# A change to a kernel

A Trainium2 kernel in raw Bass. Each change is traced through the code before it is run; then its result is given, and at the end why.

## The kernel

This version passes the check below. Parts that the changes do not touch are left out, as marked.

~~~python
import concourse.bass as bass
from concourse import mybir
from contextlib import ExitStack
import math
def flamingo_block(nc, x, ctx, xT, cT, wt, wzT, wpT, wg, aT, bT, wq, keysT, norms, out):
    f32 = mybir.dt.float32
    f32r = mybir.dt.float32r
    ALU = mybir.AluOpType
    ACT = mybir.ActivationFunctionType
    NB, T, P, D = x.shape
    C = T * P
    HALF = 512
    NH = D // HALF
# ... lines 14 to 18 left out
    KD = D // P
    KN = NN // P
    KH = KD // 2
# ... lines 22 to 28 left out
    USES = T * NH
    N_LOTS = KD + KN * NH
    with ExitStack() as stack:
        def sb(name, shape, dt=f32):
            return stack.enter_context(nc.sbuf_tensor(name, shape, dt))
# ... lines 34 to 38 left out
        def sem(name):
            return stack.enter_context(nc.semaphore(name))
# ... lines 41 to 43 left out
        with nc.sbuf_tensor("xT_first", [P, KD, C], f32) as xT_first, nc.sbuf_tensor("cT_first", [P, KD, C], f32) as cT_first:
            pass
        B_hi, B_lo, B_raw = split("B", [P, KN, D])
        Wp_hi, Wp_lo, Wp_raw = split("Wp", [P, T, C])
        Wu_hi, Wu_lo = sb("Wu_hi", [P, T, C], f32r), sb("Wu_lo", [P, T, C], f32r)
        Wg_sb = sb("Wg_sb", [P, T, C])
        x_sb, c_sb = sb("x_sb", [P, T, D]), [sb(f"c_sb{i}", [P, T, D]) for i in range(2)]
        c_hi, c_lo = sb("c_hi", [P, T, D], f32r), sb("c_lo", [P, T, D], f32r)
        xT_hi, xT_lo, xT_raw = split("xT", [P, KD, C])
        cT_hi, cT_lo, cT_raw = split("cT", [P, KD, C])
# ... lines 54 to 57 left out
        M_hi, M_lo = sb("M_hi", [P, T, C], f32r), sb("M_lo", [P, T, C], f32r)
        cb_sb, products = sb("cb_sb", [P, C]), sb("products", [P, T, C])
# ... lines 60 to 68 left out
        x_st, x_mv = sb("x_st", [P, T, NH * 6]), sb("x_mv", [P, T, 2])
        x_ve, x_rs, neg_x = sb("x_ve", [P, T]), sb("x_rs", [P, T]), sb("neg_x", [P, T])
        c_sum, beta = sb("c_sum", [P, T]), sb("beta", [P, T])
        u_st, u_mv, neg_u = sb("u_st", [P, T, NH * 6]), sb("u_mv", [P, T, 2]), sb("neg_u", [P, T])
# ... lines 73 to 92 left out
            h, i = divmod(j - KD, KN)
            cols = slice(h * HALF, (h + 1) * HALF)
            return B_hi[:, i, cols], B_lo[:, i, cols], B_raw[:, i, cols]
        z_ps = [stack.enter_context(nc.psum_tensor(f"z_ps{i}", [P, HALF], f32)) for i in range(2)]
# ... lines 97 to 105 stand in the diff
        x_in, c_in, xT_in, cT_in = sems("x_in", T), sems("c_in", 2 * T), sems("xT_in", NH), sems("cT_in", NH)
        first_xT_in, first_cT_in = sems("first_xT_in", NH), sems("first_cT_in", NH)
        norms_in, wt_in, wz_in, wq_in, keys_in, wp_in, wg_in = (
            sem("norms_in"), sem("wt_in"), sem("wz_in"), sem("wq_in"), sem("keys_in"), sem("wp_in"), sem("wg_in"))
# ... lines 110 to 122 left out
        gram_done, cb_done, cb_s, M_fixed, M_hi_s, M_lo_s = (
            sem("gram_done"), sem("cb_done"), sem("cb_s"), sem("M_fixed"), sem("M_hi_s"), sem("M_lo_s"))
        u_done, u_mean, u_copied, u_stats = sem("u_done"), sem("u_mean"), sem("u_copied"), sem("u_stats")
        n_done, mean_sum, mean_read, att_rows, u_rows = (
            sem("n_done"), sem("mean_sum"), sem("mean_read"), sem("att_rows"), sem("u_rows"))
# ... lines 128 to 130 left out
        hT_done, hT_hi_s, hT_lo_s = sem("hT_done"), sem("hT_hi_s"), sem("hT_lo_s")
        z_done, max_done, exp_done, zg_done = sem("z_done"), sem("max_done"), sem("exp_done"), sem("zg_done")
        zT_done, zT_hi_s, zT_lo_s = sem("zT_done"), sem("zT_hi_s"), sem("zT_lo_s")
        out_done, out_added = sem("out_done"), sem("out_added")
# ... lines 135 to 137 left out
        def per_tile(n, t):
            return T * n + t + 1
        def from_second(n, t):
            return T * (n - 1) + t + 1
        def from_third(n, h):
            return NH * (n - 2) + h + 1
        def per_use(n, k):
            return USES * n + k + 1
        def half_of(h):
            return slice(h * KH, (h + 1) * KH)
        def use(k):
            t, h = divmod(k, NH)
# ... lines 150 to 152 left out
        def u_uses(n):
            return [NH * t + h for t in u_tiles(n) for h in range(NH)]
        def u_tile(n, t):
            return per_tile(n, list(u_tiles(n)).index(t))
# ... lines 157 to 167 stand in the diff
            return a.rearrange("p (c j) -> p j c", c=P)
        @block.sync
        def _(sp):
            def load_transposes(n):
                for h in range(NH):
                    if n >= 2 and h == 0:
                        sp.wait_ge(gram_done, per_tile(n - 1, T - 1))
                    sp.dma_start(xT_raw[:, half_of(h), :], xT[n][:, half_of(h), :]).then_inc(xT_in[h], 16)
                    sp.dma_start(cT_raw[:, half_of(h), :], cT[n][:, half_of(h), :]).then_inc(cT_in[h], 16)
            def load_first_transposes():
                for h in range(NH):
# ... lines 179 to 185 left out
            def load_c(n):
                for t in range(T):
                    if n > 1 and turned_h(n - 2):
                        sp.wait_ge(hT_done, per_use(n - 2, NH * t + 1))
                    elif n > 1:
                        sp.wait_ge(w_done, per_tile(n - 2, t))
                    sp.dma_start(c_sb[n % 2][:, t, :], ctx[n, t]).then_inc(c_in[n % 2 * T + t], 16)
            def load_first_c():
                for h in range(NH):
# ... lines 195 to 200 left out
            def store(n, t):
                sp.wait_ge(out_added, per_use(n, NH * t + NH - 1))
# ... lines 203 to 212 left out
            for j in range(KD, KD + KN):
                load_lot(j)
            load_x(1)
            for j in range(KD + KN, N_LOTS):
# ... lines 217 to 225 stand in the diff
                elif n > 1:
                    sp.wait_ge(zT_done, per_tile(n - 1, T - 1))
                sp.dma_start(z_turned, z_rows[t]).then_inc(z_back[t], 16)
            def write_w(t, n):
                sp.wait_ge(w_done, per_tile(n, t))
                sp.dma_start(w_scratch[t], uw[n % 2][:, t, :].rearrange("p (i d) -> p i d", i=4)).then_inc(w_out[t], 16)
            def read_w(t, n):
                sp.wait_ge(w_out[t], 16 * (n - 1))
                sp.dma_start(c_sb[n % 2][:, t, :], w_rows[t]).then_inc(w_back[t], 16)
            load_transposes(2)
            load_x(2)
            load_c(3)
            for t in range(T):
                store(0, t)
            for b in range(1, NB - 1):
# ... lines 241 to 260 stand in the diff
                sp.wait_ge(out_added, per_use(NB - 1, k))
                sp.dma_start(out[NB - 1, t][:, cols], uw[(NB - 1) % 2][:, t, cols]).then_inc(stored[t], 16)
            for t in range(T):
                sp.wait_ge(stored[t], 16 * (NB - 1 + NH))
        @block.gpsimd
        def _(pool):
# ... lines 267 to 278 left out
            def pieces():
                return [slice(i * HALF, (i + 1) * HALF) for i in range(NH)]
            def transposes_low(h, n, hi, lo, came, hi_s, lo_s):
                pool.wait_ge(hi_s, from_third(n, h))
                for i in range(2):
                    chunks = slice(h * KH + 2 * i, h * KH + 2 * i + 2)
# ... lines 285 to 291 left out
            def xT_low(h, n):
                transposes_low(h, n, xT_hi, xT_lo, xT_raw, xT_hi_s, xT_lo_s)
            def cT_low(h, n):
                transposes_low(h, n, cT_hi, cT_lo, cT_raw, cT_hi_s, cT_lo_s)
# ... lines 296 to 314 left out
            def x_root(n):
                pool.wait_ge(x_var, n + 1)
                pool.tensor_tensor(x_rs[:, :], x_ve[:, :], minus_half[:, :], ALU.pow).then_inc(x_rstd, 1)
            def y_root(n):
                pool.wait_ge(y_var, n + 1)
                pool.tensor_tensor(y_rs[:, :], y_ve[:, :], minus_half[:, :], ALU.pow).then_inc(y_rstd, 1)
            def w_root(n):
# ... lines 322 to 324 left out
                if n > 1:
                    pool.wait_ge(zg_done, per_tile(n - 1, T - 1))
                pool.tensor_tensor(w_rs[:, :], w_ve[:, :], minus_half[:, :], ALU.pow).then_inc(w_rstd, 1)
            x_root(0)
# ... lines 329 to 331 left out
            y_root(0)
            pool.wait_ge(w_done, per_tile(0, T - 1))
            for j in range(KH + 1, KD):
# ... lines 335 to 341 left out
            x_root(1)
            x_add(1)
            y_root(1)
            pool.wait_ge(w_done, per_tile(1, T - 1))
            xT_low(0, 2)
            cT_low(0, 2)
            xT_low(1, 2)
            w_root(1)
            cT_low(1, 2)
            x_root(2)
            c_low(2)
# ... lines 353 to 373 stand in the diff
            act.dma_start(wz_sb, wzT).then_inc(wz_in, 16)
            act.dma_start(wq_sb, wq).then_inc(wq_in, 16)
            act.dma_start(keys_sb, keysT).then_inc(keys_in, 16)
            act.dma_start(norms_sb[:, :], norms).then_inc(norms_in, 16)
# ... lines 378 to 383 left out
            def c_high(t, n):
# ... lines 385 to 387 left out
                elif n > 1:
                    act.wait_ge(u_done, per_use(n - 1, USES - 1))
                if n == 0:
                    for h in range(NH):
# ... lines 392 to 396 left out
            def cb_copy(n):
                act.wait_ge(cb_done, n + 1)
                if n > 0:
                    act.wait_ge(M_fixed, per_tile(n - 1, T - 1))
                act.activation(cb_sb[:, :], cb_space(n), ACT.Copy).then_inc(cb_s, 1)
# ... lines 402 to 405 left out
                                   bias=u_mv[:, t, 1:2]).then_inc(u_rows, 1)
            def M_high(n):
                act.wait_ge(x_rstd, n + 1)
                for t in range(T):
# ... lines 410 to 418 stand in the diff
                            act.wait_ge(stored[t], 16 * (n - 1))
                    act.activation(uw[n % 2][:, t, cols], w_ps[k][:, :], ACT.Identity,
                                   bias=neg_u[:, t:t + 1]).then_inc(u_copied, 1)
            def w_square(n, tiles=range(T)):
                for t in tiles:
                    act.wait_ge(w_done, per_tile(n, t))
                    unused = (zT_hi, zT_lo)[t][:, :, :].rearrange("p t n -> p (t n)")
                    squares = unused if n == 0 else stage[:, 0:D]
                    if n > 0:
                        act.wait_ge(w_squared, per_tile(n, t) - 1)
                    act.activation(squares, uw[n % 2][:, t, :], ACT.Square, scale=1.0 / math.sqrt(D),
                                   accum_out=w_sq[:, t:t + 1]).then_inc(w_squared, 1)
            def hT_high(t, n):
                for g in range(2):
                    act.wait_ge(hT_done, per_use(n, 2 * t + g))
                    act.activation(hT_hi[:, t, g * HALF:(g + 1) * HALF], t_ps[g][:, :],
                                   ACT.Copy).then_inc(hT_hi_s, 1)
# ... lines 436 to 444 left out
            def residual(n):
                act.wait_ge(kappa_done, per_tile(n, T - 1))
                act.wait_ge(w_squared, per_tile(n, T - 1))
                act.wait_ge(hT_done, per_use(n, USES - 1))
# ... lines 449 to 451 left out
            def scale_ctx(n):
                act.wait_ge(beta_done, n + 1)
                if n == 0:
                    act.wait_ge(u_done, per_use(0, USES - 1))
                else:
                    act.wait_ge(c_lo_s, from_second(n, T - 1))
# ... lines 458 to 460 left out
            def exps(t, n):
                act.wait_ge(max_done, per_tile(n, t))
                act.activation(gate_space(t, n)[0], sc[:, :], ACT.Exp, bias=neg_max[:, 0:1]).then_inc(exp_done, 1)
            def zT_high(t, n):
                act.wait_ge(zT_done, per_tile(n, t))
                act.activation(zT_hi[:, t, :], t_ps[0][:, :], ACT.Copy).then_inc(zT_hi_s, 1)
# ... lines 467 to 470 left out
            act.activation(Wu_first[:, :, :], z_ps[0][:, :].rearrange("p (t c) -> p t c", t=T), ACT.Copy).then_inc(wu_s, 1)
# ... lines 472 to 477 left out
            cb_copy(0)
# ... lines 479 to 481 left out
            u_copy(0)
# ... lines 483 to 485 left out
            act.activation(A_hi[:, :, NN:ZC], t_ps[0][:, :].rearrange("p (k e) -> p k e", k=KD),
# ... lines 487 to 490 left out
            hT_high(0, 0)
            w_square(0)
            hT_high(1, 0)
            for j in range(KD + KN, KD + KN + 2):
                lot_high(j)
            u_copy(1)
# ... lines 497 to 500 left out
            exps(0, 0)
            offsets(0)
            scale_ctx(1)
            exps(1, 0)
            zT_high(0, 0)
            cb_copy(1)
            M_high(1)
            u_variance(1)
            zT_high(1, 0)
# ... lines 510 to 513 left out
            hT_high(0, 1)
            cT_high(1, 2)
            w_square(1)
            hT_high(1, 1)
            offsets(1)
            def transposes_high(n):
                for h in range(NH):
                    xT_high(h, n)
                    cT_high(h, n)
            for b in range(1, NB - 1):
                m = b + 1
                if b == 1:
                    for t in range(T):
                        c_high(t, m)
                    residual(b)
# ... lines 529 to 560 stand in the diff
            exps(1, NB - 1)
            zT_high(1, NB - 1)
        @block.vector
        def _(dve):
# ... lines 565 to 574 left out
            def x_plus_ctx(n):
                dve.wait_ge(c_lo_s, from_second(n, T - 1))
# ... lines 577 to 580 left out
            def x_row_stats(t, n):
                dve.wait_ge(x_in[t], 16 * (n + 1))
                for h in range(NH):
# ... lines 584 to 591 left out
            def x_stats(n):
                for t in range(T):
                    x_row_stats(t, n)
                x_moments(n)
# ... lines 596 to 601 left out
            def gram_fix(n):
                dve.wait_ge(cb_s, n + 1)
                settle()
                for t in range(T):
                    dve.wait_ge(gram_done, per_tile(n, t))
                    dve.scalar_tensor_tensor(gram_bank(n, t)[:, 0:C], cb_sb[:, :], neg_x[:, t:t + 1], gram_bank(n, t)[:, 0:C],
                                             ALU.mult, ALU.add).then_inc(M_fixed, 1)
            def M_low(n):
                for t in range(T):
# ... lines 611 to 618 stand in the diff
                        step(dve.bn_stats(u_st[:, t, 6 * h:6 * h + 6], w_ps[k][:, :]))
                    settle()
                    instruction = dve.bn_aggr(u_mv[:, t, :], u_st[:, t, :])
                    instruction.then_inc(u_stats, 1)
                    dve.wait_ge(u_stats, u_tile(n, t))
                    dve.tensor_scalar(neg_u[:, t:t + 1], u_mv[:, t, 0:1], -1.0, None, ALU.mult).then_inc(u_mean, 1)
            def att_reduce(n):
# ... lines 626 to 628 left out
                for t in range(T):
                    rows = n_bank(n)[:, t * C:(t + 1) * C]
                    last = dve.tensor_tensor_reduce(out=rows, in0=rows, in1=Wg_sb[:, t, :], scale=1.0, scalar=0.0,
                                                    op0=ALU.mult, op1=ALU.add, accum_out=att_var[:, t:t + 1])
                    last.then_inc(att_rows, 1)
            def group_deviation(n):
                dve.wait_ge(mean_sum, n + 1)
                dve.tensor_tensor(u_dev[:, :], u_mv[:, :, 0], t_ps[1][:, 0:T], ALU.subtract).then_inc(mean_read, 1)
# ... lines 637 to 641 left out
            def slopes(n, meanwhile=None):
                dve.wait_ge(va_sum, n + 1)
                dve.tensor_copy(va[:, :], t_ps[1][:, 0:2 * T]).then_inc(va_read, 1)
                dve.wait_ge(va_read, n + 1)
                step(dve.scalar_tensor_tensor(a2[:, :], va[:, 0:T], float(GROUP * GROUP), va[:, 0:T],
                                              ALU.mult, ALU.mult))
                step(dve.scalar_tensor_tensor(att[:, :], va[:, 0:T], float(GROUP), gnw_t[:, :],
                                              ALU.mult, ALU.mult))
                settle()
                for t in range(T):
                    last = dve.tensor_scalar(y_ve[:, t:t + 1], a2[:, t:t + 1], va[:, T + t:T + t + 1], EPS,
                                             ALU.mult, ALU.add)
                last.then_inc(y_var, 1)
                if meanwhile:
                    meanwhile()
                dve.wait_ge(y_rstd, n + 1)
                step(dve.tensor_tensor(slope[:, :], att[:, :], y_rs[:, :], ALU.mult))
                settle()
            def first_w(k):
                t, g = divmod(k, NH)
                rows, sums = (parts(a[0][:, t, :])[:, g * KH:(g + 1) * KH, :] for a in (uw, c_sb))
                dve.wait_ge(u_copied, per_use(0, NH * t + NH - 1))
                dve.wait_ge(xt_done, per_tile(0, t))
                dve.scalar_tensor_tensor(rows, rows, slope[:, t:t + 1], sums, ALU.mult, ALU.add).then_inc(
                                             w_done if k % NH == NH - 1 else w_half, 1)
            def w_tiles(n):
                for t in range(T):
                    dve.wait_ge(u_copied, u_use(n, NH * t + NH - 1))
# ... lines 670 to 672 left out
            def hT_low(t, n, halves=range(2)):
                for g in halves:
                    at = (slice(None), t, slice(g * HALF, (g + 1) * HALF))
                    dve.wait_ge(hT_hi_s, per_use(n, 2 * t + g))
                    dve.tensor_tensor(hT_lo[at], t_ps[g][:, :], hT_hi[at].bitcast(f32),
                                      ALU.subtract).then_inc(hT_lo_s, 1)
            def hT_turn(t, n):
                dve.wait_ge(w_back[t], 16 * (n - 1))
                rows = c_sb[n % 2][:, t, :].rearrange("p (g c j) -> p g j c", g=4, c=32)
                for g in range(NH):
# ... lines 683 to 689 stand in the diff
                                  rows[:, :, g * 4:g * 4 + 4, :]).then_inc(hT_done, 1)
                hT_low(t, n)
# ... lines 692 to 703 stand in the diff
                                  ALU.subtract).then_inc(zT_lo_s, 1)
            def gate(t, n):
                banks = z_banks(t, n)
                ex, g_rec = gate_space(t, n)
# ... lines 708 to 722 left out
                                              accum_out=g_sum[:, :]))
                settle()
                step(dve.reciprocal(g_rec, g_sum[:, :]))
                settle()
# ... lines 727 to 733 stand in the diff
                for i, (e, k) in enumerate(((0, E0), (E0, E1))):
                    last = dve.scalar_tensor_tensor(
                        zg_sb[:, e * RANK:(e + k) * RANK].rearrange("p (e r) -> p e r", r=RANK),
                        banks[i][:, 0:k * RANK].rearrange("p (e r) -> p e r", r=RANK), g_scale[:, :],
                        eg[:, e:e + k].unsqueeze(2).to_broadcast([P, k, RANK]), ALU.mult, ALU.mult)
                last.then_inc(zg_done, 1)
            def add_out(k, n):
                t, cols = use(k)
                dve.wait_ge(res_done, per_tile(n, t))
                dve.wait_ge(out_done, per_use(n, k))
                dve.scalar_tensor_tensor(uw[n % 2][:, t, cols], w_ps[k][:, :], tg2[:, 0:1], uw[n % 2][:, t, cols],
                                         ALU.mult, ALU.add).then_inc(out_added, 1)
# ... lines 746 to 750 left out
            x_stats(0)
# ... lines 752 to 761 left out
            u_statistics(0)
# ... lines 763 to 769 left out
            dve.tensor_tensor(A_lo[:, :, NN:ZC], t_ps[0][:, :].rearrange("p (k e) -> p k e", k=KD),
# ... lines 771 to 776 left out
            slopes(0, two_lots)
            for k in range(NH * T - 1):
                first_w(k)
            hT_low(0, 0, (0,))
            first_w(NH * T - 1)
            hT_low(0, 0, (1,))
            lot_low(4)
            u_statistics(1)
            hT_low(1, 0)
            x_row_stats(0, 1)
            gate(0, 0)
# ... lines 788 to 790 left out
            gate(1, 0)
            zT_low(0, 0)
# ... lines 793 to 796 left out
            zT_low(1, 0)
            slopes(1)
            w_tiles(1)
            add_out(0, 0)
            add_out(1, 0)
            hT_low(0, 1)
            add_out(2, 0)
            add_out(3, 0)
            x_stats(2)
            hT_low(1, 1)
# ... lines 807 to 843 stand in the diff
            add_out(0, NB - 1)
            zT_low(1, NB - 1)
            for k in range(1, USES):
                add_out(k, NB - 1)
        @block.tensor
        def _(pe):
            def whole_gram(n, between={}):
# ... lines 851 to 853 left out
                else:
                    pe.wait_ge(zg_done, per_tile(0, 0))
                for t in range(T):
                    for k in range(KD):
                        if k % KH == 0 and t == 0:
                            pe.wait_ge((first_xT_in, xT_in)[n][k // KH], 16)
                            pe.wait_ge((first_cT_in, cT_in)[n][k // KH], 16)
                        last = pe.matmul(gram_bank(n, t)[:, 0:C], rows[:, k, t * P:(t + 1) * P], columns[:, k, :],
                                         start=(k == 0), stop=(k == KD - 1))
# ... lines 863 to 873 stand in the diff
                            pe.wait_ge(xT_lo_s, from_third(n, k // KH))
                            pe.wait_ge(cT_lo_s, from_third(n, k // KH))
                        for a, c in ((xT_hi, cT_hi), (xT_hi, cT_lo), (xT_lo, cT_hi)):
# ... lines 877 to 887 stand in the diff
                    last = pe.transpose(cb_space(n)[:, t * P:(t + 1) * P], c_sum[:, t:t + 1].to_broadcast([P, P]),
                                        ident[:, :])
                last.then_inc(cb_done, 1)
            def first_u():
                pe.wait_ge(wu_s, 1)
                for k in range(USES):
# ... lines 894 to 896 left out
                    for c in range(T):
                        last = pe.matmul(w_ps[k][:, :], Wu_first[:, c, t * P:(t + 1) * P], c_sb[0][:, c, cols],
                                         start=(c == 0), stop=(c == T - 1))
                    last.then_inc(u_done, 1)
            def u_product(n, between={}):
                if n == 1:
                    pe.wait_ge(wu_lo_s, 1)
                for i, k in enumerate(u_uses(n)):
                    t, cols = use(k)
# ... lines 906 to 915 stand in the diff
                        for w, v in ((Wu_hi, c_hi), (Wu_hi, c_lo), (Wu_lo, c_hi)):
                            last = pe.matmul(w_ps[k][:, :], w[:, c, rows], v[:, c, cols],
                                             start=(c == 0 and w is Wu_hi and v is c_hi),
                                             stop=(c == T - 1 and w is Wu_lo))
                    last.then_inc(u_done, 1)
                    if i in between:
                        between[i]()
            def first_n():
                pe.wait_ge(wp_in, 16)
                pe.wait_ge(M_hi_s, per_tile(0, T - 1))
                for t in range(T):
                    for c in range(T):
                        last = pe.matmul(z_ps[0][:, t * C:(t + 1) * C], Wp_raw[:, c, t * P:(t + 1) * P],
                                         M_first[:, c, :], start=(c == 0), stop=(c == T - 1))
                last.then_inc(n_done, 1)
            def n_product(n):
                pe.wait_ge(M_lo_s, from_second(n, T - 1))
                if n == 1:
# ... lines 934 to 940 stand in the diff
                            last = pe.matmul(n_bank(n)[:, t * C:(t + 1) * C], w[:, c, t * P:(t + 1) * P], v[:, c, :],
                                             start=(c == 0 and w is Wp_hi and v is M_hi),
                                             stop=(c == T - 1 and w is Wp_lo))
                last.then_inc(n_done, 1)
# ... lines 945 to 950 stand in the diff
                pe.wait_ge(att_rows, per_tile(n, T - 1))
                pe.wait_ge(u_rows, per_tile(n, T - 1))
                pe.matmul(t_ps[1][:, 0:2 * T], group_mean[:, :], att_var[:, :], start=True,
                          stop=True).then_inc(va_sum, 1)
            def hT(t, n):
                for g in range(2):
                    if n == 0 and g == 0:
                        pe.wait_ge(w_half, t + 1)
                    else:
                        pe.wait_ge(w_done, per_tile(n, t))
                    if t > 0:
                        pe.wait_ge(hT_lo_s, per_use(n, g))
                    elif g == 0 and n > 0:
                        pe.wait_ge(zT_lo_s, per_tile(n - 1, T - 1))
                    elif g == 1:
                        pe.wait_ge(va_read, n + 1)
                    rows = parts(uw[n % 2][:, t, :])
                    for k in range(4):
                        last = pe.transpose(t_ps[g][:, k * P:k * P + P], rows[:, 4 * g + k, :], ident[:, :])
                    last.then_inc(hT_done, 1)
# ... lines 971 to 977 stand in the diff
                    if k % KH == 0:
                        pe.wait_ge(hT_lo_s if low else hT_hi_s, per_use(n, 2 * t + k // KH))
                    if n == 0 and t == 0 and not low:
                        by_dve = range(2, KH + 1)
                        pe.wait_ge(lot_lo_s if k in by_dve else lot_lo_p,
                                   k - 1 if k in by_dve else k + 1 if k < 2 else k - len(by_dve) + 1)
                    for w in (A_hi,) if low else (A_hi, A_lo):
                        for i in range(2):
                            last = pe.matmul(banks[i][:, 0:ZH], (hT_lo if low else hT_hi)[:, t, k * P:k * P + P],
                                             w[:, k, i * ZH:(i + 1) * ZH], start=(k == 0 and not low and w is A_hi),
                                             stop=(k == KD - 1 and low == 1))
                    if (k, low) in between:
                        between[k, low]()
                last.then_inc(z_done, 1)
            def zT(t, n):
                pe.wait_ge(zg_done, per_tile(n, t))
                if t == 0:
                    pe.wait_ge(hT_lo_s, per_use(n, USES - NH))
                else:
                    pe.wait_ge(zT_lo_s, per_tile(n, t - 1))
                for k in range(KN):
                    last = pe.transpose(t_ps[0][:, k * P:k * P + P], parts(zg_sb[:, :])[:, k, :], ident[:, :])
                last.then_inc(zT_done, 1)
            def out_product(k, n, between={}):
                t, cols = use(k)
                pe.wait_ge(zT_hi_s, per_tile(n, t))
                if n + 1 < NB:
                    pe.wait_ge(u_copied, u_use(n + 1, k))
                for j in range(KN):
                    if n == 0 and t == 0:
                        pe.wait_ge(lot_lo_p, KH + 1 + KN * k + j + 1)
                    row = slice(j * P, j * P + P)
                    for w in (B_hi, B_lo):
                        pe.matmul(w_ps[k][:, :], zT_hi[:, t, row], w[:, j, cols], start=(j == 0 and w is B_hi),
                                  stop=False)
                    if j in between:
                        between[j]()
                pe.wait_ge(zT_lo_s, per_tile(n, t))
                for j in range(KN):
                    last = pe.matmul(w_ps[k][:, :], zT_lo[:, t, j * P:(j + 1) * P], B_hi[:, j, cols], start=False,
                                     stop=(j == KN - 1))
                last.then_inc(out_done, 1)
            def keep_busy(times):
                for _ in range(times):
                    pe.transpose(w_ps[3][:, 0:P], ident[:, :], ident[:, :])
# ... lines 1023 to 1026 left out
            for o in range(T):
                for c in range(T):
                    last = pe.matmul(z_ps[0][:, c * C + o * P:c * C + o * P + P], wt_nat[:, o, c * P:c * P + P],
# ... lines 1030 to 1034 left out
            ctx_sums(0)
            whole_gram(0)
            group_means(0)
            pe.wait_ge(wq_in, 16)
            pe.wait_ge(keys_in, 16)
            for k in range(KD):
                last = pe.matmul(t_ps[0][:, k * NE:k * NE + NE], wq_sb[:, k * P:k * P + P], keys_sb,
# ... lines 1042 to 1044 left out
            u_product(1, {0: lambda: group_att_var(0)})
            pe.wait_ge(router_lo_s, 1)
            hT(0, 0)
            z_product(0, 0, {(KH - 1, 0): lambda: hT(1, 0)})
            pe.wait_ge(u_copied, u_use(1, USES - 1))
            z_product(1, 0)
            zT(0, 0)
            whole_gram(1, {0: lambda: ctx_sums(1)})
            group_means(1)
            out_product(0, 0)
            n_product(1)
            zT(1, 0)
            out_product(1, 0, {1: lambda: group_att_var(1)})
            out_product(2, 0)
            hT(0, 1)
            out_product(3, 0)
            z_product(0, 1, {(KH - 1, 0): lambda: hT(1, 1)})
            gram(2)
            ctx_sums(2)
            for b in range(1, NB - 1):
# ... lines 1065 to 1082 stand in the diff
            out_product(1, last_n, {2: lambda: zT(1, last_n)})
            out_product(2, last_n)
            out_product(3, last_n)
def kernel(**inputs):
# ... lines 1087 to 1131 left out
~~~

## The check

Each version is built for the chip and then run in the instruction-level simulator with its race detector on. The run must end, and the outputs must be finite and agree with the reference within bounds. A version can fail by a data race, a semaphore race, a deadlock, NaN or inf, wrong values, a read of memory that it has not written, or a refusal by the build. The simulator fills memory that was never written with NaN and refuses most reads of bytes that still belong to an earlier tile.

## Change 1, to the kernel above

~~~diff
--- before.py
+++ after.py
@@ -97,9 +97,9 @@
         t_ps = [stack.enter_context(nc.psum_tensor(f"t_ps{i}", [P, HALF], f32)) for i in range(2)]
         w_ps = [stack.enter_context(nc.psum_tensor(f"w_ps{i}", [P, HALF], f32)) for i in range(4)]
         def gram_bank(n, t):
-            return w_ps[t] if n == 2 else z_ps[t]
+            return w_ps[T + t] if n == 2 else z_ps[t]
         def z_banks(t, n):
-            return w_ps[NH:USES] if t == 1 and n in (0, NB - 1) else z_ps
+            return z_ps if t == 0 else w_ps[NH:USES] if n in (0, NB - 1) else w_ps[0:NH]
         def gate_space(t, n):
             bank = z_banks(t, n)[1]
             return bank[:, ZH:ZH + NE], bank[:, ZH + NE:ZH + NE + 1]
@@ -157,11 +157,11 @@
         def u_use(n, k):
             return per_use(n, u_uses(n).index(k))
         def turned_h(n):
-            return n >= 2
-        def turned_z(t, n):
-            return 1 <= n < NB - 1 and not (t == 1 and n == NB - 2)
+            return 2 <= n < NB - 1
+        def turned_z(n):
+            return 1 <= n < NB - 1
         def n_bank(n):
-            return z_ps[0] if n < 2 else t_ps[0]
+            return z_ps[0] if n < 2 else t_ps[1]
         def cb_space(n):
             return t_ps[1][:, 0:C] if n < 3 else z_ps[1][:, C:2 * C]
         def parts(a):
@@ -217,9 +217,10 @@
                 load_lot(j)
             load_transposes(1)
             load_c(2)
-            def turn_z(t, n):
+            def write_z(t, n):
                 sp.wait_ge(zg_done, per_tile(n, t))
                 sp.dma_start(z_scratch[t], zg_sb[:, :].rearrange("p (i d) -> p i d", i=4)).then_inc(z_out[t], 16)
+            def read_z(t, n):
                 sp.wait_ge(z_out[t], 16 * n)
                 if t > 0:
                     sp.wait_ge(zT_done, per_tile(n, t - 1))
@@ -241,20 +242,24 @@
                 m = b + 1
                 if b > 1 and m + 1 < NB:
                     load_x(m + 1)
-                turn_z(0, b)
+                write_z(0, b)
+                read_z(0, b)
                 if b == 1:
                     load_transposes(m + 1)
+                write_z(1, b)
+                if b == 1:
                     load_x(m + 1)
-                write_w(0, m)
-                write_w(1, m)
-                read_w(0, m)
-                read_w(1, m)
-                if turned_z(1, b):
-                    turn_z(1, b)
+                read_z(1, b)
+                if turned_h(m):
+                    write_w(0, m)
+                    write_w(1, m)
+                    read_w(0, m)
+                    read_w(1, m)
+                if m + 2 < NB:
+                    load_transposes(m + 2)
                 store(b, 0)
                 if m + 2 < NB:
                     load_c(m + 2)
-                    load_transposes(m + 2)
                 store(b, 1)
             for k in range(USES):
                 t, cols = use(k)
@@ -353,21 +358,19 @@
             x_shift(2)
             for m in range(2, NB):
                 if m + 1 < NB:
-                    xT_low(0, m + 1)
-                    cT_low(0, m + 1)
-                if m == 2:
-                    y_root(m)
-                if m + 1 < NB:
-                    xT_low(1, m + 1)
-                    cT_low(1, m + 1)
-                if m > 2:
-                    y_root(m)
+                    for h in range(NH):
+                        xT_low(h, m + 1)
+                        cT_low(h, m + 1)
+                    if m > 2:
+                        x_root(m + 1)
+                y_root(m)
                 if m + 1 < NB:
                     pool.wait_ge(w_done, per_tile(m, T - 1))
                     c_low(m + 1)
                 w_root(m)
                 if m + 1 < NB:
-                    x_root(m + 1)
+                    if m == 2:
+                        x_root(m + 1)
                     x_shift(m + 1)
         @block.scalar
         def _(act):
@@ -410,9 +413,11 @@
                     act.wait_ge(M_fixed, per_tile(n, t))
                     act.activation((M_first if n == 0 else M_hi)[:, t, :], gram_bank(n, t)[:, 0:C], ACT.Copy,
                                    scale=x_rs[:, t:t + 1]).then_inc(M_hi_s, 1)
-            def u_copy(n):
+            def u_copy(n, tiles=range(T)):
                 for k in u_uses(n):
                     t, cols = use(k)
+                    if t not in tiles:
+                        continue
                     if k % NH == 0:
                         act.wait_ge(u_mean, u_tile(n, t))
                         if n > 1:
@@ -529,32 +534,34 @@
                     exps(0, b)
                     cb_copy(m)
                     M_high(m)
-                    u_copy(m)
-                    transposes_high(m + 1)
                 else:
                     if m + 1 < NB:
                         transposes_high(m + 1)
+                    exps(0, b)
                     residual(b)
-                    exps(0, b)
-                    u_copy(m)
+                exps(1, b)
+                u_copy(m, (1,))
+                if b == 1 or m + 1 == NB:
+                    zT_high(0, b)
+                u_copy(m, (0,))
+                if b == 1:
+                    transposes_high(m + 1)
+                elif m + 1 < NB:
+                    cb_copy(m + 1)
                 if m + 1 < NB:
                     for t in range(T):
                         c_high(t, m + 1)
-                zT_high(0, b)
-                w_square(m, (0,))
-                exps(1, b)
-                w_square(m, (1,))
+                    if b > 1:
+                        zT_high(0, b)
+                w_square(m)
                 offsets(m)
-                if not turned_z(1, b):
-                    zT_high(1, b)
-                hT_high(0, m)
-                if m + 1 < NB:
+                zT_high(1, b)
+                if b == 1:
                     cb_copy(m + 1)
-                hT_high(1, m)
-                if turned_z(1, b):
-                    zT_high(1, b)
                 if m + 1 < NB:
                     M_high(m + 1)
+                hT_high(0, m)
+                hT_high(1, m)
             residual(NB - 1)
             exps(0, NB - 1)
             zT_high(0, NB - 1)
@@ -611,8 +618,10 @@
                     dve.wait_ge(M_hi_s, per_tile(n, t))
                     dve.scalar_tensor_tensor(M_lo[:, t, :], gram_bank(n, t)[:, 0:C], x_rs[:, t:t + 1],
                                              M_hi[:, t, :].bitcast(f32), ALU.mult, ALU.subtract).then_inc(M_lo_s, 1)
-            def u_statistics(n):
+            def u_statistics(n, tiles=range(T)):
                 for t in u_tiles(n):
+                    if t not in tiles:
+                        continue
                     for h in range(NH):
                         k = NH * t + h
                         dve.wait_ge(u_done, u_use(n, k))
@@ -683,7 +692,7 @@
                     if t > 0:
                         dve.wait_ge(hT_lo_s, per_use(n, g))
                     elif g == 0:
-                        dve.wait_ge(zT_lo_s, per_tile(n - 1, 0 if turned_z(1, n - 1) else T - 1))
+                        dve.wait_ge(zT_lo_s, per_tile(n - 1, T - 1))
                     else:
                         dve.wait_ge(va_read, n + 1)
                     dve.transpose(t_ps[g][:, :].rearrange("p (j r g) -> p g j r", j=4, g=4),
@@ -692,12 +701,11 @@
             def zT_turn(t, n):
                 dve.wait_ge(z_back[t], 16 * n)
                 if t == 0:
-                    dve.wait_ge(att_rows, per_tile(n + 1, T - 1))
+                    dve.wait_ge(hT_lo_s, per_use(n, USES - 1))
                 else:
-                    dve.wait_ge(hT_lo_s, per_use(n + 1, USES - 1))
+                    dve.wait_ge(zT_lo_s, per_tile(n, t - 1))
                 dve.transpose(t_ps[0][:, :].rearrange("p (j r g) -> p g j r", j=4, g=4),
                               z_turned.rearrange("p (g c j) -> p g j c", g=4, c=32)).then_inc(zT_done, 1)
-                zT_low(t, n)
             def zT_low(t, n):
                 dve.wait_ge(zT_hi_s, per_tile(n, t))
                 dve.tensor_tensor(zT_lo[:, t, :], t_ps[0][:, :], zT_hi[:, t, :].bitcast(f32),
@@ -727,7 +735,7 @@
                 step(dve.tensor_scalar(g_scale[:, :], g_rec, w_rs[:, t:t + 1], None, ALU.mult))
                 settle()
                 before = (t - 1, n) if t > 0 else (T - 1, n - 1)
-                if turned_z(*before):
+                if turned_z(before[1]):
                     dve.wait_ge(z_out[before[0]], 16 * before[1])
                 elif before[1] >= 0:
                     dve.wait_ge(zT_done, per_tile(before[1], before[0]))
@@ -807,37 +815,57 @@
             minus_means(2)
             for b in range(1, NB - 1):
                 m = b + 1
+                early = b == 1 or m + 1 == NB
                 if b == 1:
                     gate(0, b)
                     gram_fix(m)
                     M_low(m)
-                    u_statistics(m)
                     x_plus_ctx(m)
                 else:
                     x_plus_ctx(m)
                     gate(0, b)
-                    u_statistics(m)
+                    if m + 1 < NB:
+                        x_stats(m + 1)
+                gate(1, b)
+                u_statistics(m, (1,))
+                if early:
+                    zT_turn(0, b)
+                    zT_low(0, b)
                 att_reduce(m)
+                u_statistics(m, (0,))
                 group_deviation(m)
-                slopes(m, lambda: zT_turn(0, b))
+                slopes(m, lambda: zT_turn(1 if early else 0, b))
                 w_tiles(m)
-                gate(1, b)
-                add_out(0, b)
+                if early:
+                    zT_low(1, b)
+                else:
+                    zT_low(0, b)
+                if b == 1:
+                    x_stats(m + 1)
                 if m + 1 < NB:
-                    x_stats(m + 1)
                     minus_means(m + 1)
-                if not turned_z(1, b):
+                if not early:
+                    zT_turn(1, b)
                     zT_low(1, b)
-                add_out(1, b)
-                hT_turn(0, m)
-                hT_turn(1, m)
-                if turned_z(1, b):
-                    zT_turn(1, b)
+                if b == 1:
+                    add_out(0, b)
+                    add_out(1, b)
                 if m + 1 < NB:
                     gram_fix(m + 1)
                     M_low(m + 1)
-                add_out(2, b)
-                add_out(3, b)
+                if b > 1:
+                    add_out(0, b)
+                    add_out(1, b)
+                if turned_h(m):
+                    hT_turn(0, m)
+                    add_out(2, b)
+                    hT_turn(1, m)
+                    add_out(3, b)
+                else:
+                    hT_low(0, m)
+                    add_out(2, b)
+                    add_out(3, b)
+                    hT_low(1, m)
             gate(0, NB - 1)
             zT_low(0, NB - 1)
             gate(1, NB - 1)
@@ -863,11 +891,13 @@
                     last.then_inc(gram_done, 1)
                     if t in between:
                         between[t]()
-            def gram(n):
+            def gram(n, between={}):
                 for t in range(T):
                     if n == 2:
-                        pe.wait_ge(out_added, per_use(0, t))
-                    elif t > 0:
+                        pe.wait_ge(out_added, per_use(0, T + t))
+                    elif t == 0:
+                        pe.wait_ge(zg_done, per_tile(n - 2, 0))
+                    else:
                         pe.wait_ge(cb_s, n + 1)
                     for k in range(KD):
                         if k % KH == 0 and t == 0:
@@ -877,11 +907,13 @@
                             last = pe.matmul(gram_bank(n, t)[:, 0:C], a[:, k, t * P:(t + 1) * P], c[:, k, :],
                                              start=(k == 0 and a is xT_hi and c is cT_hi),
                                              stop=(k == KD - 1 and a is xT_lo))
+                        if (t, k) in between:
+                            between[t, k]()
                     last.then_inc(gram_done, 1)
             def ctx_sums(n):
                 pe.wait_ge(c_hi_s, per_tile(n, T - 1))
                 if n >= 3:
-                    pe.wait_ge(zg_done, per_tile(n - 2, T - 1))
+                    pe.wait_ge(zg_done, per_tile(n - 2, 0))
                 elif n > 0:
                     pe.wait_ge(hT_lo_s, per_use(n - 1, USES - 1))
                 for t in range(T):
@@ -906,10 +938,12 @@
                     rows = slice(t * P, t * P + P)
                     if n == 1:
                         pe.wait_ge(u_copied, u_use(0, k))
-                    elif k >= T:
+                    elif k < T:
+                        pe.wait_ge(zg_done, per_tile(n - 1, T - 1))
+                    elif n == 2:
+                        pe.wait_ge(M_lo_s, from_second(n, k - T))
+                    else:
                         pe.wait_ge(out_added, per_use(n - 2, k))
-                    elif n == 2:
-                        pe.wait_ge(M_lo_s, from_second(n, k))
                     for c in range(T):
                         if i == 0:
                             pe.wait_ge(c_lo_s, from_second(n, c))
@@ -934,7 +968,7 @@
                     pe.wait_ge(wp_lo_s, 1)
                 else:
                     pe.wait_ge(hT_lo_s, per_use(n - 1, USES - 1))
-                    pe.wait_ge(zT_lo_s, per_tile(n - 2, T - 1))
+                    pe.wait_ge(cb_s, n + 1)
                 for t in range(T):
                     for c in range(T):
                         for w, v in ((Wp_hi, M_hi), (Wp_hi, M_lo), (Wp_lo, M_hi)):
@@ -945,6 +979,8 @@
             def group_means(n):
                 pe.wait_ge(u_stats, per_tile(n, T - 1))
                 pe.wait_ge(cb_s, n + 1)
+                if n >= 2:
+                    pe.wait_ge(att_rows, per_tile(n, T - 1))
                 pe.matmul(t_ps[1][:, 0:T], group_mean[:, :], u_mv[:, :, 0], start=True,
                           stop=True).then_inc(mean_sum, 1)
             def group_att_var(n):
@@ -971,7 +1007,7 @@
             def z_product(t, n, between={}):
                 banks = z_banks(t, n)
                 if t > 0 and 0 < n < NB - 1:
-                    pe.wait_ge(zg_done, per_tile(n, t - 1))
+                    pe.wait_ge(out_added, per_use(n - 1, NH - 1))
                 if t == 0 and 2 <= n < NB - 1:
                     pe.wait_ge(M_lo_s, from_second(n + 1, T - 1))
                 for k, low in ((g * KH + i, low) for g in range(2) for low in range(2) for i in range(KH)):
@@ -1065,18 +1101,25 @@
                 m = b + 1
                 if b > 1:
                     z_product(0, b)
-                u_product(m)
-                n_product(m)
-                z_product(1, b, {(0, 0): lambda: group_means(m), (1, 1): lambda: group_att_var(m)})
-                out_product(0, b)
-                out_product(1, b, {} if turned_z(1, b) else {2: lambda: zT(1, b)})
-                if m + 1 < NB:
+                z_product(1, b)
+                u_product(m, {1: lambda: n_product(m)})
+                if 1 < b < NB - 2:
                     ctx_sums(m + 1)
-                    gram(m + 1)
+                    gram(m + 1, {(0, 3): lambda: group_means(m), (0, 6): lambda: group_att_var(m)})
+                    out_product(0, b)
+                    out_product(1, b)
+                else:
+                    out_product(0, b, {2: lambda: group_means(m)})
+                    out_product(1, b, {0: lambda: group_att_var(m)})
+                    if b == 1:
+                        ctx_sums(m + 1)
+                        gram(m + 1)
                 out_product(2, b)
+                if not turned_h(m):
+                    hT(0, m)
                 out_product(3, b)
             last_n = NB - 1
-            z_product(0, last_n)
+            z_product(0, last_n, {(KH - 1, 0): lambda: hT(1, last_n)})
             pe.wait_ge(out_added, per_use(last_n - 1, USES - 1))
             z_product(1, last_n, {(KD - 2, 0): lambda: zT(0, last_n)})
             out_product(0, last_n)
~~~

### Trace

1. Hunks in order.
- `gram_bank(2,t)` moves to w_ps[2+t]. `z_banks(1,n)` becomes w_ps[0:2] for middle blocks.
- `turned_h` excludes NB-1, and `turned_z` covers both tiles. `n_bank(n>=2)` becomes t_ps[1].
- SP: `turn_z` is split into `write_z`/`read_z`, the w traffic is guarded by `turned_h(m)`, and `load_transposes(m+2)` moves earlier.
- Pool: `x_root`, `y_root` and the low passes are reordered.
- ACT: `u_copy` takes tiles; `zT_high`, `cb_copy`, `c_high`, `M_high` and `hT_high` are reordered.
- DVE: `u_statistics` takes tiles; the waits of `hT_turn` and `zT_turn` change; `zT_low` is split out; the loop is reordered.
- PE: waits change in `gram`, `ctx_sums`, `u_product`, `n_product`, `group_means` and `z_product`; the loop is reordered, and hT runs on PE for the last block.

2. Sizes. `x_st` with NH * 6, `Wg_sb` [P,T,C] and the pairs `(zT_hi, zT_lo)[t]` fit T=2. `half_of`, `by_dve = range(2, KH+1)` and (KH-1, 0) fit D=1024, so NH=2, KD=8, KH=4, USES=4, P=128, C=256. NB is not printed. The branches `1 < b < NB - 2` and `if m > 2: x_root(m + 1)` under m+1<NB are only live for NB>=5.

3. Does gram(2) in w_ps[2], w_ps[3] overwrite out results? PE waits `out_added, per_use(0, T + t)` = 3, then 4, which are the adds that read w_ps[2] and w_ps[3]. DVE issues add_out(2,0) and add_out(3,0) before the loop. The bank is free at that point.

4. z_product(1,b) in w_ps[0:2]: it waits `out_added, per_use(n - 1, NH - 1)`; for b=1 that is 2, the readers of w_ps[0] and w_ps[1]. u_product(m) with k<T waits zg_done(m-1,1), after gate(1,b) has read those banks. For n=2 and k=2,3 it waits M_lo_s(2, k-2), the last reader of gram banks w_ps[2], w_ps[3]. These reuses are covered.

5. n_bank in t_ps[1]: n_product(m) waits for all of hT_lo_s(m-1) and for `cb_s, n + 1`, so cb_space(2) in t_ps[1] has been read. group_means waits att_rows before writing t_ps[1][:,0:2]. DVE runs att_reduce(m) before u_statistics(m,(0,)) and group_deviation, which agrees with PE's n_product inside u_product. The line that increments u_rows for m>=2 and the body of `u_tiles` are left out; nothing is concluded from them.

6. t_ps[0]: zT_turn(0,b) waits hT_lo_s(b,3), zT_turn(1,b) waits zT_lo_s(b,0), and hT_turn(0,m) g=0 waits zT_lo_s(b,1). On DVE, zT_low(1,b) precedes hT_turn in both the early and the other order. No cycle arises inside DVE.

7. First trip, b=1, m=2. ACT: c_high(0..1,2), residual(1), exps(0,1), cb_copy(2), M_high(2), exps(1,1), u_copy tile 1, zT_high(0,1), u_copy tile 0, transposes_high(3), c_high(0..1,3), w_square(2), offsets(2), zT_high(1,1), cb_copy(3), M_high(3). PE: z_product(1,1), u_product(2), out_product 0 and 1, ctx_sums(3), gram(3). ctx_sums(3) needs c_hi_s for block 3, and c_high(.,3) stands before cb_copy(3) on ACT. It also needs zg_done(1,0), given by gate(0,1). This trip has its context sums in the right order.

8. Middle trip, b=2, m=3, with NB>=5, so m+1=4<NB. ACT order: transposes_high(4), exps(0,2), residual(2), exps(1,2), u_copy(3,(1,)), u_copy(3,(0,)), then through `elif m + 1 < NB: cb_copy(m + 1)` cb_copy(4), and only then `for t in range(T): c_high(t, m + 1)`, that is c_high(0,4) and c_high(1,4).

9. What does cb_copy(4) need? `act.wait_ge(cb_done, n + 1)` = 5. The printed increment of cb_done is `last.then_inc(cb_done, 1)` in ctx_sums, one per call. Calls 0, 1, 2 and 3 give 4, so the fifth is ctx_sums(4).

10. What does ctx_sums(4) need? `pe.wait_ge(c_hi_s, per_tile(n, T - 1))` = 2*4+1+1 = 10. Its operand `c_sum` also belongs to block 4. Blocks 0 to 3 supply tiles up to 8. Is c_high(.,4) issued anywhere earlier? The only loop calls are c_high(t,m) when b==1 (block 2) and c_high(t,m+1) (block 3 at b=1, block 4 at b=2). The increment line of c_high is left out, but the name and the per_tile count put it on that call. The removed order had c_high(m+1) before cb_copy(m+1).

11. Can anything let ACT past cb_copy(4)? The Trainium skill's PSUM page, in its passage on engine and sequencer instructions, calls the ScalarE queue strict FIFO, and the semaphore wait stands earlier in ACT's own program. c_high(0,4) cannot start. PE reaches ctx_sums(4) in the branch `1 < b < NB - 2` (b=2, NB>=5) and waits for c_hi_s 10. For NB=5 that branch is false at b=2 (2<3 is true, so it is in fact taken). ACT waits on PE and PE waits on ACT: a closed cycle, on every schedule.

12. Remaining places. SP's removed w traffic for the last block matches PE's hT(0,m), which reads uw directly. `hT_low(0, m)` before add_out(2,b) follows PE's out_product(2,b), hT(0,m). hT(1,last) inside z_product at (3,0) feeds ACT's hT_high(1,m), after hT_high(0,m). Pool's x_root(m+1) needs x_var from x_stats(m+1), issued before gate(1,b) on DVE.

13. Weighing. The bank moves checked in steps 3 to 6 have ordering waits. The cycle of steps 8 to 11 is deterministic whenever NB>=5, and the added middle branch is written for that case. It would be met at b=2, before any wrong value could reach an output. The remaining doubt is NB and the hidden body of c_high. The forecast is a deadlock between ACT's cb_copy(4) and PE's ctx_sums(4).

Verdict before the run: it deadlocks (chance of passing: 9 in 100).

### Result

The version deadlocked.

~~~text
DeadlockException: Deadlock detected!
simulate(): machine quiescent with 8 timeline(s) still parked — deadlock:
  Core 0: PE waits for ACT, ACT waits for PE.
  Core 0: PE is stuck at I-3222 (EventSemaphore, just before kernel.py:920): c_hi_s (Sem158) is 8 and must be >= 10. ACT I-827 (Activation, kernel.py:398) would add 1, but comes 3 instructions after I-823, where ACT is stuck; 7 more instructions would add to it.
  Core 0: ACT is stuck at I-823 (EventSemaphore, just before kernel.py:404): cb_done (Sem171) is 4 and must be >= 5. PE I-3224 (Matmult, kernel.py:920) would add 1, but comes 2 instructions after I-3222, where PE is stuck; 3 more instructions would add to it.
  Core 0: DVE is stuck at I-1603 (TensorTensor, kernel.py:645): mean_sum (Sem181) is 3 and must be >= 4. PE I-3243 (Matmult, kernel.py:984) would add 1, but comes 17 instructions after I-3222, where PE is stuck; 4 more instructions would add to it.
  Core 0: SP is stuck at I-162 (DMACopy, kernel.py:229): zT_done (Sem201) is 4 and must be >= 5. PE I-4513 (Matmult, kernel.py:1035) would add 1, but comes 1145 instructions after I-3222, where PE is stuck; 11 more instructions would add to it.
  Core 0: PL is stuck at I-441 (TensorTensor, kernel.py:325): y_var (Sem187) is 3 and must be >= 4. DVE I-1615 (TensorScalarPtr, kernel.py:661) would add 1, but comes 8 instructions after I-1603, where DVE is stuck; 4 more instructions would add to it.
~~~

## Trying a fix

Steps 8 to 11 found this fault. ACT at I-823 is cb_copy(4), holding cb_done at 4 of 5; PE at I-3222 is ctx_sums(4), holding c_hi_s at 8 of 10. Moving that copy behind both c_high calls breaks the cycle; the other parked engines only follow.

~~~diff
--- before.py
+++ after.py
@@ -547,10 +547,9 @@
                 if b == 1:
                     transposes_high(m + 1)
-                elif m + 1 < NB:
-                    cb_copy(m + 1)
                 if m + 1 < NB:
                     for t in range(T):
                         c_high(t, m + 1)
                     if b > 1:
+                        cb_copy(m + 1)
                         zT_high(0, b)
                 w_square(m)
~~~

With both c_high calls issued first, c_hi_s can reach 10, ctx_sums(4) can raise cb_done to 5, and cb_copy(4) can release tile 1 of gram(4). Its M_fixed wait belongs to block 3, already fixed. Standing before zT_high(0, b), it needs nothing from slopes. No count changes. The remaining risk is a hidden race or cycle in later trips, where stage and the omitted waits cannot be checked. Chance of passing: 83 in 100.

The patched version passed the check.

The pass confirms that moving `cb_copy(m + 1)` behind the two `c_high` calls cures the cycle, and that no second fault stood behind it in the simulator; the patched version was not run on a chip. No wait was added or dropped. Only the early place of the copy in trips with b > 1 is given up; the bank moves, split copies and the middle branch remain. The worry about `stage` rested on left-out lines.

## Why change 1 failed

The rule is that a wait may not depend, directly or through other engines, on an instruction that stands later in the waiting engine's own stream. It follows from each engine running its stream in order: `cb_copy(n)` needs `ctx_sums(n)`, which needs `c_high(.,n)`. Before the change, `c_high` of block m + 1 preceded `cb_copy(m + 1)` on ACT.

A chip would hang too: the Trainium skill's page on debugging hangs names an unsatisfiable set of semaphore waits as a usual cause, and no timing breaks this one.

The trace in hindsight. The forecast of a deadlock was right, and steps 8 to 11 decided it. Step 11 says "For NB=5 that branch is false at b=2"; 1 < 2 < 3 is true, as its own parenthesis concedes. Step 12 says that `x_stats` of block m + 1 is "issued before gate(1,b) on DVE"; at b = 1 it comes after `gate(1, b)` and `zT_low(1, b)`, and only b > 1 fits. The doubt about NB is settled: the increment of I-827 and the 7 others bring `c_hi_s` from 8 to 16, so NB = 8. The hidden increment of `c_high` was inferred from its name, and the message confirms it. Step 13 says that the cycle is met "before any wrong value could reach an output"; that is false as a guarantee, since SP is stuck in `read_z(1, 2)` and has already passed `store(0, t)` and `store(1, t)`. Steps 3 to 6 did not decide this run; the patched version keeps the bank moves that they examine, and it passed.

To carry over. When waits or the instructions that increment semaphores are moved within one engine's program order, write down for each wait concerned which instruction increments it, what that one and those before it in its stream wait for, and so on along the chain, and check that no increment the chain needs stands later in the same engine's stream. Do this for a middle trip as well as the first, since the branches differ.
